# A change to a kernel

A Trainium2 kernel in raw Bass. Each change is traced through the code before it is run; then its result is given, and at the end why.

## The inputs

The reference program's inputs, by name, type and shape:

~~~text
x: float32 [2048, 256]
adj: float32 [2048, 2048]
L0_gnn_W: float32 [256, 256]
L0_gnn_b: float32 [256]
L0_ffn_w_rms1: float32 [256]
L0_ffn_w_rms2: float32 [256]
L0_ffn_W_in: float32 [256, 1024]
L0_ffn_conv_w: float32 [512, 1, 4]
L0_ffn_conv_b: float32 [512]
L0_ffn_W_x: float32 [512, 64]
L0_ffn_W_dt: float32 [32, 512]
L0_ffn_b_dt: float32 [512]
L0_ffn_A_log: float32 [512, 16]
L0_ffn_Dp: float32 [512]
L0_ffn_W_out: float32 [512, 256]
L0_ffn_W_gate: float32 [256, 8]
L0_ffn_W1: float32 [8, 256, 512]
L0_ffn_b1: float32 [8, 512]
L0_ffn_W2: float32 [8, 512, 256]
L0_ffn_b2: float32 [8, 256]
~~~

## The kernel

This version passes the check below. Parts that the changes do not touch are left out, as marked.

~~~python
import math
from contextlib import ExitStack
import concourse.bass as bass
from concourse import mybir
F32 = mybir.dt.float32
ALU = mybir.AluOpType
ACT = mybir.ActivationFunctionType
AX = mybir.AxisListType.X
P = 128
BLK = 512
EPS = 1e-5
SCAN_EPS = 1e-12
def await_ge(eng, sem, value):
    eng.wait_ge(sem, value)
    if not isinstance(value, int):
        eng.nop(nofuse=True)
class Steps:
    def __init__(self, eng, sem, start):
        self.eng, self.sem, self.n, self.start = eng, sem, 0, start
    def did(self, ins):
        ins.then_inc(self.sem, 1)
        self.n += 1
    def wait(self, back=0):
        await_ge(self.eng, self.sem, self.start + (self.n - back))
def build(nc, x, adj, gnn_w, gnn_b, w_rms1, w_rms2, w_in, conv_w, conv_b, w_x, w_dt, b_dt, a_log,
          d_skip, w_out, w_gate, w1, b1, w2, b2, out):
    L, D = x.shape
    DI = w_out.shape[0]
    NS = a_log.shape[1]
    DTR = w_dt.shape[0]
    NE = w_gate.shape[1]
    NT = L // P
    NB = L // BLK
    TB = BLK // P
    CD = D // P
    CI = DI // P
    XD = DTR + 2 * NS
    assert (CD, CI, TB, NB, NS, NE, XD) == (2, 4, 4, 4, 16, 8, 64)
    gnn_rows = nc.dram_tensor("gnn_rows", [L, D], F32, kind="Internal").ap()
    norm_rows = nc.dram_tensor("norm_rows", [L, D], F32, kind="Internal").ap()
    bc_rows = nc.dram_tensor("bc_rows", [2 * NS, L], F32, kind="Internal").ap()
# ... lines 42 to 44 left out
    with ctx:
        def sb(name, shape):
            return ctx.enter_context(nc.sbuf_tensor(name, shape, F32))
        def sem(name):
            return ctx.enter_context(nc.semaphore(name))
        arena = sb("arena", [P, NB, NT, BLK])
        U0, G0, D0, S0 = 0, CI, 2 * CI, 3 * CI
        low = sb("low", [P, 23040])
        def view(at, *dims):
            n = math.prod(dims)
            v = low[:, at:at + n]
            if len(dims) == 2:
                v = v.rearrange("p (a b) -> p a b", a=dims[0])
            elif len(dims) == 3:
                v = v.rearrange("p (a b c) -> p a b c", a=dims[0], b=dims[1])
            return v
# ... lines 61 to 68 left out
        stage = view(12288, CI, BLK + 4)
        xdbl = view(14400, BLK)
        win_sb = view(16384, CD, 2 * DI)
        wT = view(18432, CD, D)
        gb_bc = view(18944, D)
        wx_sb = view(19200, CI, XD)
        wdt_sb = view(19456, DI)
        wout_sb = view(21504, CI, D)
# ... lines 77 to 102 left out
        qr = sb("qr", [P, 2 * TB])
        qt = sb("qt", [P, 2 * TB])
        VECS = 2 * CD + 3 * CI + NE * CI
        vec_rows = sb("vec_rows", [VECS, P])
        vecs = sb("vecs", [P, VECS])
        w1c, w2c = vecs[:, 0:CD], vecs[:, CD:2 * CD]
        cb, bdt, dp = (vecs[:, 2 * CD + i * CI:2 * CD + (i + 1) * CI] for i in range(3))
        B1 = 2 * CD + 3 * CI
        cw = sb("cw", [P, CI, 4])
        amat = sb("amat", [P, CI, NS])
        ahalf = sb("ahalf", [P, CI, NS])
        carry = sb("carry", [P, CI, NS])
        tot = sb("tot", [P, CI, NB])
        suffix = sb("suffix", [P, CI, NB])
        eps_c = sb("eps_c", [P, 1])
        wg_sb = sb("wg_sb", [P, CD, NE])
        b2_sb = sb("b2_sb", [NE, D])
        ss = sb("ss", [P, TB])
        ssv = sb("ssv", [P, TB])
        r2 = sb("r2", [P, TB])
        r2t = sb("r2t", [P, TB])
        gw = sb("gw", [P, TB, 1 + NE])
        gmax = sb("gmax", [P, TB])
        gsum = sb("gsum", [P, TB])
        ps = ctx.enter_context(nc.psum_tensor("ps", [P, 8, BLK], F32))
        consts_loaded = sem("consts_loaded")
        x_loaded = sem("x_loaded")
        adj_loaded = [sem(f"adj_loaded{i}") for i in range(4)]
        pool_made = sem("pool_made")
        w_turned = sem("w_turned")
        w_kept = sem("w_kept")
        diag_added = sem("diag_added")
        row_summed = sem("row_summed")
        adj_turned = sem("adj_turned")
        adj_kept = sem("adj_kept")
        dve_a = sem("dve_a")
        act_a = sem("act_a")
        roots_a = sem("roots_a")
        z_made = sem("z_made")
        gcn_done = sem("gcn_done")
        gT_kept = sem("gT_kept")
        wmm_done = sem("wmm_done")
        q_made = sem("q_made")
        q_rooted = sem("q_rooted")
        dve_b = sem("dve_b")
        dve_d = sem("dve_d")
        x1_made = sem("x1_made")
        pre_made = sem("pre_made")
        normed_made = sem("normed_made")
        pre_turned = sem("pre_turned")
        preT_kept = sem("preT_kept")
        inproj_done = sem("inproj_done")
        inproj_used = sem("inproj_used")
        conv_done = sem("conv_done")
        u_made = sem("u_made")
        xdbl_done = sem("xdbl_done")
        xdbl_kept = sem("xdbl_kept")
        dt_done = sem("dt_done")
        act_soft = sem("act_soft")
        soft_made = sem("soft_made")
        dt_abs = sem("dt_abs")
# ... lines 164 to 166 left out
        phase_a = sem("phase_a")
        skip_made = sem("skip_made")
        r_made = sem("r_made")
        dve_r = sem("dve_r")
# ... lines 171 to 212 left out
        NP_CHUNK = NS * 2
        HEAD = 4
        BODY = 6
        STEPS = (NS - HEAD) // BODY
        SLOTS = 4
        assert (HEAD + STEPS * BODY, STEPS * SLOTS, BODY * 2) == (NS, NE, SLOTS * 3)
        NX = 2 + NE
        CONSTS = 16
        def xrow_block(k):
            return low[:, bass.ds(k * (TB * D), TB * D)].rearrange("p (t d) -> p t d", t=TB)
        @block.sync
        def _(sync):
            def const(to, of):
                sync.dma_start(to, of).then_inc(consts_loaded, 16)
            def load_adj(t, s, first):
                if not first:
                    await_ge(sync, row_summed, t - 3)
                    await_ge(sync, adj_turned, 4 * (t - 3))
                sync.dma_start(ring[:, s, :], adj_t[t, :, :]).then_inc(adj_loaded[s], 16)
# ... lines 232 to 254 left out
            def save(k):
                await_ge(sync, x1_made, k + 1)
                sync.dma_start(gnn_rows.rearrange("(k t p) d -> k p t d", p=P, t=TB)[k],
                               xrow_block(k)).then_inc(rows_saved, 16)
                await_ge(sync, normed_made, TB * (k + 1))
                sync.dma_start(norm_rows.rearrange("(k t p) d -> k p t d", p=P, t=TB)[k],
                               normed).then_inc(rows_saved, 16)
                await_ge(sync, xdbl_kept, k + 1)
                sync.dma_start(bc_rows.rearrange("n (k l) -> k n l", k=NB)[k],
                               xdbl[DTR:XD, :]).then_inc(bc_saved, 16)
            with sync.Fori(0, NB) as k:
                save(k)
            def load_bc(c, n, s, first):
                if not first:
                    await_ge(sync, bu_made, NP_CHUNK * c + 2 * (n - 1))
                    await_ge(sync, weighted, NP_CHUNK * c + 2 * (n - 1))
                    if isinstance(c, int) and (c == 0 or c == 1 and n < 2):
                        await_ge(sync, pool_weighted, NP_CHUNK * c + 2 * (n - 1))
                sync.dma_start(bc[:, s, :, :],
                               bc_rows.rearrange("(a n) (k l) -> k n a l", a=2, k=NB)[c, n]
                               .partition_broadcast(P)).then_inc(bc_loaded[s], 16)
            def load_rows(c):
                if not isinstance(c, int) or c > 0:
                    await_ge(sync, acc_made, TB * (NX * (c - 1) + 1))
                sync.dma_start(xm, norm_rows.rearrange("(k t p) d -> k p t d", p=P, t=TB)[c])\
                    .then_inc(normed_loaded, 16)
            def load_gnn(c):
                await_ge(sync, xm_turned, c + 1)
                sync.dma_start(xm, gnn_rows.rearrange("(k t p) d -> k p t d", p=P, t=TB)[c])\
                    .then_inc(gnn_loaded, 16)
            def store(c):
                await_ge(sync, acc_done, c + 1)
                sync.dma_start(out.rearrange("(k t p) d -> k p t d", p=P, t=TB)[c], acc)\
                    .then_inc(out_saved, 16)
            def head(c):
                for n in range(2):
                    load_bc(c, n, n, False)
                load_rows(c - 1)
                store(c - 2)
                for n in range(2, HEAD):
                    load_bc(c, n, n % 2, False)
            def rest(c):
                with sync.Fori(0, STEPS) as g:
                    for i in range(BODY):
                        load_bc(c, HEAD + BODY * g + i, i % 2, False)
# ... lines 300 to 312 left out
            rest(1)
            with sync.Fori(2, NB) as c:
                head(c)
                load_gnn(c - 1)
                rest(c)
            load_rows(NB - 1)
            store(NB - 2)
            load_gnn(NB - 1)
            store(NB - 1)
            await_ge(sync, out_saved, 16 * NB)
        @block.gpsimd
        def _(pool):
            pool.memset(ident[:, :], 0.0).then_inc(pool_made, 1)
            pool.wait_ge(pool_made, 1)
            pool.affine_select(out=ident[:, :], in_=ident[:, :], compare_op=ALU.not_equal, fill=1.0,
                               base=0, pattern=[[-1, P]], channel_multiplier=1).then_inc(pool_made, 1)
            pool.memset(ones, 1.0).then_inc(pool_made, 1)
            pool.memset(eps_c[:, :], EPS).then_inc(pool_made, 1)
            pool.memset(carry[:, :, :], 0.0).then_inc(pool_made, 1)
            pool.memset(gw[:, :, 0:1], 1.0).then_inc(pool_made, 1)
            pool.wait_ge(pool_made, 6)
            def add_eye(t, s, loaded):
                await_ge(pool, adj_loaded[s], 16 * loaded)
                d = ring[:, s, bass.ds(t * P, P)]
                pool.tensor_tensor(d, d, ident[:, :], ALU.add).then_inc(diag_added, 1)
            for s in range(4):
                add_eye(s, s, 1)
            with pool.Fori(1, NT // 4) as it:
                for s in range(4):
                    add_eye(4 * it + s, s, it + 1)
            await_ge(pool, diag_added, NT)
            pool.nop().then_inc(phase_a, 1)
            def b_times(c, n, s, hf, first):
                pair = NP_CHUNK * c + 2 * n + hf
                if hf == 0:
                    await_ge(pool, bc_loaded[s], 16 * (c * (NS // 2) + (n - s) // 2 + 1))
                if not first:
                    await_ge(pool, scanned, 2 * (pair - 1))
                pool.tensor_tensor(bu[:, hf, :, :],
                                   arena[:, c, S0 + 2 * hf:S0 + 2 * hf + 2, :],
                                   bc[:, s, 0:1, :].broadcast_to([P, 2, BLK]), ALU.mult)\
                    .then_inc(bu_made, 1)
            def add_up(c, n, hf):
                pair = NP_CHUNK * c + 2 * n + hf
                await_ge(pool, weighted, pair + 1)
                y = arena[:, c, U0 + 2 * hf:U0 + 2 * hf + 2, :]
                pool.tensor_tensor(y, y, yc[:, hf, :, :], ALU.add).then_inc(summed, 1)
            def weigh_half(n, s, hf):
                pair = 2 * n + hf
                await_ge(pool, lifted, pair + 1)
                if not isinstance(pair, int) or pair >= 2:
                    await_ge(pool, summed, pair - 1)
                pool.tensor_tensor(yc[:, hf, 1, :], gate[:, hf, 1, :], bc[:, s, 1, :], ALU.mult)\
                    .then_inc(pool_weighted, 1)
            def chunk_0():
                def state(n, s, last):
                    for hf in range(2):
                        weigh_half(n, s, hf)
                        if not last:
                            b_times(0, n + 1, 1 - s, hf, False)
                await_ge(pool, skip_made, 1)
                await_ge(pool, rows_saved, 32 * NB)
                for hf in range(2):
                    b_times(0, 0, 0, hf, True)
                pool.wait_ge(phase_a, 4)
                for s in range(2):
                    state(s, s, False)
                with pool.Fori(1, NS // 2 - 1) as g:
                    for s in range(2):
                        state(2 * g + s, s, False)
                for s in range(2):
                    state(NS - 2 + s, s, s == 1)
            def chunk(c, after_0):
                for hf in range(2):
                    b_times(c, 0, 0, hf, False)
                    if not after_0:
                        add_up(c - 1, NS - 1, hf)
                b_times(c, 1, 1, 0, False)
                if after_0:
                    pool.wait_ge(y0_kept, 2)
                gate_y(c - 1)
                add_up(c, 0, 0)
                b_times(c, 1, 1, 1, False)
                add_up(c, 0, 1)
                for n in range(2, 4):
                    for hf in range(2):
                        b_times(c, n, n % 2, hf, False)
                        add_up(c, n - 1, hf)
                make_base(c - 1)
                with pool.Fori(1, NS // 4) as g:
                    for n in range(4):
                        for hf in range(2):
                            b_times(c, 4 * g + n, n % 2, hf, False)
                            add_up(c, 4 * g + n - 1, hf)
            def gate_y(c):
                await_ge(pool, summed, NP_CHUNK * (c + 1))
                for m in range(0, CI, 2):
                    pool.tensor_tensor(yg[:, m:m + 2, :], arena[:, c, U0 + m:U0 + m + 2, :],
                                       arena[:, c, G0 + m:G0 + m + 2, :], ALU.mult)\
                        .then_inc(yg_made, 1)
            def make_base(c):
                await_ge(pool, gnn_loaded, 16 * (c + 1))
                pool.tensor_tensor(acc, acc, xm, ALU.add).then_inc(acc_made, TB)
            chunk_0()
            chunk(1, True)
            with pool.Fori(2, NB) as c:
                chunk(c, False)
            for hf in range(2):
                add_up(NB - 1, NS - 1, hf)
            make_base(NB - 1)
        @block.tensor
        def _(pe):
            pe.wait_ge(pool_made, 2)
            def turn_rows(t, s, first):
                pe.wait_ge(diag_added, t + 1)
                for b in range(4):
                    if not first:
                        pe.wait_ge(adj_kept, 4 * (t - 2) + b + 1)
                    for j in range(4):
                        ins = pe.transpose(ps[:, 4 * (s % 2) + b, j * P:(j + 1) * P],
                                           ring[:, s, (4 * b + j) * P:(4 * b + j + 1) * P], ident[:, :])
                    ins.then_inc(adj_turned, 1)
            for s in range(4):
                turn_rows(s, s, s < 2)
            with pe.Fori(1, NT // 4) as it:
                for s in range(4):
                    turn_rows(4 * it + s, s, False)
            S_, W_, T_, I_ = 0, 2, 4, 6
            def gcn(k, c, lo=0, hi=NT):
                for j in range(lo, hi):
                    if isinstance(k, int) and k == 0 and c == 0:
                        pe.wait_ge(z_made, j + 1)
                    ins = pe.matmul(ps[:, S_ + c, :], z[:, j, c * P:(c + 1) * P], arena[:, k, j, :],
                                    start=(j == 0), stop=(j == NT - 1))
                if hi == NT:
                    ins.then_inc(gcn_done, 1)
# ... lines 449 to 457 left out
            gcn(0, 1)
            pe.wait_ge(w_kept, 2)
            def in_proj(k, lo, hi):
                for m in range(lo, hi):
                    if m >= 2:
                        pe.wait_ge(inproj_used, 2 * CI * k + m - 1)
                    for c in range(CD):
                        ins = pe.matmul(ps[:, I_ + m % 2, :], win_sb[:, c, m * P:(m + 1) * P],
                                        preT[:, c, :], start=(c == 0), stop=(c == CD - 1))
                    ins.then_inc(inproj_done, 1)
            def block_a(k, first, last):
                for c in range(CD):
                    pe.wait_ge(gT_kept, 2 * k + c + 1)
                    for t in range(TB):
                        ins = pe.matmul(ps[:, W_ + t // 2, (t % 2) * D:(t % 2 + 1) * D],
                                        gT[:, c, t * P:(t + 1) * P], wT[:, c, :],
                                        start=(c == 0 and t % 2 == 0), stop=(c == CD - 1),
                                        skip_group_check=True)
                        if c == CD - 1:
                            ins.then_inc(wmm_done, 1)
                if not first:
                    pe.wait_ge(dt_relu, CI * k)
                    in_proj(k - 1, CI, 2 * CI)
                if not last:
                    gcn(k + 1, 0)
                for t in range(TB):
                    pe.wait_ge(pre_made, TB * k + t + 1)
                    if t == 0 and not first:
                        pe.wait_ge(dt_relu, CI * k)
                    for c in range(CD):
                        ins = pe.transpose(ps[:, T_ + c, t * P:(t + 1) * P],
                                           pre[:, t, c * P:(c + 1) * P], ident[:, :])
                ins.then_inc(pre_turned, 1)
                pe.wait_ge(preT_kept, 2 * (k + 1))
                in_proj(k, 0, CI)
                if last:
                    in_proj(k, CI, 2 * CI)
                else:
                    gcn(k + 1, 1, 0, NT // 2)
                for c in range(CI):
                    pe.wait_ge(u_made, CI * k + c + 1)
                    ins = pe.matmul(ps[0:XD, W_, :], wx_sb[:, c, :], arena[:, k, U0 + c, :],
                                    start=(c == 0), stop=(c == CI - 1))
                ins.then_inc(xdbl_done, 1)
                if not last:
                    gcn(k + 1, 1, NT // 2, 3 * NT // 4)
                pe.wait_ge(xdbl_kept, k + 1)
                for m in range(CI):
                    pe.matmul(ps[:, T_ + m, :], wdt_sb[0:DTR, m * P:(m + 1) * P], xdbl[0:DTR, :],
                              start=True, stop=True).then_inc(dt_done, 1)
                if not last:
                    gcn(k + 1, 1, 3 * NT // 4)
# ... lines 510 to 513 left out
            pe.wait_ge(dt_done, CI * NB)
            pe.nop().then_inc(phase_a, 1)
            pe.wait_ge(phase_a, 4)
            O_, M_ = 4, 6
# ... lines 518 to 571 left out
            def second_layer(c, e, s, half):
                if half == 0:
                    pe.wait_ge(silu_made, 3 * (NE * c + e + 1))
                    pe.wait_ge(w2_loaded[s], 16 * (c * (NE // 2) + (e - s) // 2 + 1))
                pe.wait_ge(acc_made, TB * (NX * c + 1 + e) + 2 * half + 2)
                for t in range(2 * half, 2 * half + 2):
                    for m in range(CI):
                        ins = pe.matmul(ps[:, O_ + half, (t % 2) * D:(t % 2 + 1) * D],
                                        hT[:, s, m, t * P:(t + 1) * P], w2_sb[:, s, m * D:(m + 1) * D],
                                        start=(m == 0 and t % 2 == 0), stop=(m == CI - 1),
                                        skip_group_check=True)
                    ins.then_inc(exp_done, 1)
            def layers(c, e, s):
                first_layer(c, e, s, 0)
                second_layer(c, e - 1, 1 - s, 0)
                first_layer(c, e, s, 1)
                second_layer(c, e - 1, 1 - s, 1)
            def experts(c):
                first_layer(c, 0, 0, 1)
                layers(c, 1, 1)
                with pe.Fori(1, NE // 2) as g:
                    for s in range(2):
                        layers(c, 2 * g + s, s)
                for half in range(2):
                    second_layer(c, NE - 1, 1, half)
            def sum_y(n, first, last):
                for hf in range(2):
                    pair = 2 * n + hf
                    pe.wait_ge(weighted, pair + 1)
                    pe.wait_ge(pool_weighted, pair + 1)
                    for j in range(2):
                        ins = pe.matmul(ps[:, 4 + 2 * hf + j, :], ident[:, :], yc[:, hf, j, :],
                                        start=first, stop=last)
                    ins.then_inc(summed, 1)
            sum_y(0, True, False)
            with pe.Fori(1, NS - 1) as n:
                sum_y(n, False, False)
            sum_y(NS - 1, False, True)
            prep(0, True)
            experts(0)
            with pe.Fori(1, NB) as c:
                prep(c, False)
                experts(c)
        @block.scalar
        def _(act):
            def keep_rows(t, s):
                blk = (t - s) // 4 if isinstance(t, int) else t_block
                for b in range(4):
                    await_ge(act, adj_turned, 4 * t + b + 1)
                    act.activation(arena[:, blk, 4 * b:4 * b + 4, s * P:(s + 1) * P],
                                   ps[:, 4 * (s % 2) + b, :].rearrange("p (j i) -> p j i", j=4),
                                   ACT.Copy).then_inc(adj_kept, 1)
            t_block = 0
            for s in range(4):
                keep_rows(s, s)
            act.wait_ge(pool_made, 6)
            act.wait_ge(dve_a, 1)
            act.activation(sb_[:, :], mv[:, :, 1], ACT.Sqrt, bias=eps_c[:, :]).then_inc(roots_a, 1)
            with act.Fori(1, NT // 4) as it:
                t_block = it
                for s in range(4):
                    keep_rows(4 * it + s, s)
            await_ge(act, row_summed, NT)
            act.activation(sa[:, :], rowsum[:, :], ACT.Sqrt).then_inc(roots_a, 1)
            act.wait_ge(w_turned, 1)
            act.activation(wT, ps[:, 6, :].rearrange("p (a n) -> p a n", a=CD), ACT.Copy)\
                .then_inc(w_kept, 1)
            act.activation(vecs[:, :], ps[:, 7, 0:VECS], ACT.Copy).then_inc(w_kept, 1)
            await_ge(act, consts_loaded, 16 * CONSTS)
            act.activation(amat[:, :, :], amat[:, :, :], ACT.Exp).then_inc(act_a, 1)
            act.wait_ge(act_a, 1)
            act.activation(ahalf[:, :, :], amat[:, :, :], ACT.Copy, scale=-0.5).then_inc(act_a, 1)
            act.wait_ge(act_a, 2)
            act.activation(amat[:, :, :], amat[:, :, :], ACT.Copy, scale=-1.0).then_inc(act_a, 1)
            S_, W_, T_, I_ = 0, 2, 4, 6
            def softplus(k):
                for m in range(CI):
                    await_ge(act, dt_done, CI * k + m + 1)
                    act.activation(arena[:, k, D0 + m, :], ps[:, T_ + m, :], ACT.Abs,
                                   bias=bdt[:, m:m + 1]).then_inc(dt_abs, 1)
            def softplus_rest(k):
                dl = arena[:, k, D0:D0 + CI, :]
                await_ge(act, dt_abs, CI * (k + 1))
                act.activation(dl, dl, ACT.Exp, scale=-1.0).then_inc(act_soft, 1)
                await_ge(act, act_soft, k + 1)
                act.activation(dl, dl, ACT.Ln, bias=1.0).then_inc(soft_made, 1)
            def gate_silu(k):
                for m in range(CI):
                    await_ge(act, inproj_done, 2 * CI * k + CI + m + 1)
                    act.activation(arena[:, k, G0 + m, :], ps[:, I_ + m % 2, :], ACT.Silu)\
                        .then_inc(inproj_used, 1)
            def block_a(k, first, last):
                if not first:
                    softplus(k - 1)
                await_ge(act, gcn_done, 2 * k + 1)
                if not first:
                    await_ge(act, wmm_done, TB * k)
                act.activation(gT[:, 0, :], ps[:, S_, :], ACT.Copy).then_inc(gT_kept, 1)
                if not first:
                    softplus_rest(k - 1)
                    gate_silu(k - 1)
                await_ge(act, q_made, k + 1)
                act.activation(qr[:, :], q[:, :], ACT.Sqrt).then_inc(q_rooted, 1)
                await_ge(act, pre_turned, k + 1)
                act.activation(preT[:, 0, :], ps[:, T_, :], ACT.Copy, scale=w1c[:, 0:1])\
                    .then_inc(preT_kept, 1)
                for m in range(CI):
                    await_ge(act, inproj_done, 2 * CI * k + m + 1)
                    if m == 0 and not first:
                        await_ge(act, conv_done, (CI + 1) * k + 1)
                    act.activation(stage[:, m, 3:3 + BLK], ps[:, I_ + m % 2, :], ACT.Copy)
                    act.activation(arena[:, k, U0 + m, :], ps[:, I_ + m % 2, :], ACT.Copy,
                                   scale=cw[:, m, 3:4]).then_inc(inproj_used, 1)
                if last:
                    gate_silu(k)
                for m in range(CI):
                    await_ge(act, conv_done, (CI + 1) * k + m + 2)
                    act.activation(arena[:, k, U0 + m, :], arena[:, k, U0 + m, :], ACT.Silu,
                                   bias=cb[:, m:m + 1]).then_inc(u_made, 1)
                await_ge(act, xdbl_done, k + 1)
                if not first:
                    await_ge(act, bc_saved, 16 * k)
                act.activation(xdbl[0:XD, :], ps[0:XD, W_, :], ACT.Copy).then_inc(xdbl_kept, 1)
            block_a(0, True, False)
            with act.Fori(1, NB - 1) as k:
                block_a(k, False, False)
            block_a(NB - 1, False, True)
            softplus(NB - 1)
            softplus_rest(NB - 1)
            await_ge(act, soft_made, NB)
            await_ge(act, xdbl_kept, NB)
            act.nop().then_inc(phase_a, 1)
            act.wait_ge(act_a, 3)
            def load_w1(e, s):
                act.dma_start(w1_sb[:, s, :].rearrange("p (a n) -> p a n", a=CD),
                              w1.rearrange("e (a p) n -> e p a n", p=P)[e]).then_inc(w1_loaded[s], 16)
            def load_w2(e, s):
                act.dma_start(w2_sb[:, s, :].rearrange("p (a n) -> p a n", a=CI),
                              w2.rearrange("e (a p) n -> e p a n", p=P)[e]).then_inc(w2_loaded[s], 16)
            def decay(c, n, hf, first):
                pair = NP_CHUNK * c + 2 * n + hf
                if not first:
                    await_ge(act, weighted, pair - 1)
                    if isinstance(c, int) and c == 0:
                        await_ge(act, pool_weighted, pair - 1)
                for m in range(2 * hf, 2 * hf + 2):
                    act.activation(ps[:, m, :], arena[:, c, D0 + m, :], ACT.Exp,
                                   scale=amat[:, m, bass.ds(n, 1)]).then_inc(a_made, 1)
            def tanh(c, n, hf):
                for m in range(2 * hf, 2 * hf + 2):
                    act.activation(gate[:, hf, m % 2, :], rsum[:, m, :], ACT.Tanh,
                                   scale=ahalf[:, m, bass.ds(n, 1)], bias=-0.5 * math.log(SCAN_EPS))\
                        .then_inc(gate_made, 1)
            def hidden(c, e, s, moved):
                count = NE * c + e
                for m in range(2, CI):
                    await_ge(act, hid_done, CI * count + m + 1)
                    act.activation(hT[:, s, m, :], ps[:, 6 + m % 2, :], ACT.Silu,
                                   bias=vecs[:, bass.ds(B1 + CI * e + m, 1)]).then_inc(silu_made, 1)
                await_ge(act, hid_read, count + 1)
                await_ge(act, hid_moved, count + 1)
                act.activation(hT[:, s, 0:moved, :], hT[:, s, 0:moved, :], ACT.Silu).then_inc(silu_made, 1)
            def start_expert(c, e, s, func):
                await_ge(act, hid_done, CI * (NE * c + e) + 2)
                load_w2(e, s)
                act.activation(hT[:, s, 1, :], ps[:, 7, :], func,
                               bias=vecs[:, bass.ds(B1 + CI * e + 1, 1)]).then_inc(hid_moved, 1)
            def squares(c):
                await_ge(act, v_made, c + 1)
                for t in range(TB):
                    act.activation(yg[:, t, 0:D], acc[:, t, :], ACT.Square, accum_out=ss[:, t:t + 1])\
                        .then_inc(ss_made, 1)
                await_ge(act, ss_made, TB * (c + 1))
                act.activation(r2[:, :], ss[:, :], ACT.Sqrt, scale=1.0 / D, bias=eps_c[:, :])\
                    .then_inc(ss_rooted, 1)
            def keep_xmT(c):
                await_ge(act, xm_turned, c + 1)
                act.activation(xmT[:, 0, :], ps[:, 6, :], ACT.Copy, scale=w2c[:, 0:1])\
                    .then_inc(xmT_kept, 1)
            def gate_exp(c):
                await_ge(act, logit_made, c + 1)
                act.activation(gw[:, :, 1:], gw[:, :, 1:], ACT.Exp).then_inc(gexp_made, 1)
            def chunk(c, first_chunk):
                if first_chunk:
                    act.wait_ge(skip_made, 1)
                else:
                    act.wait_ge(pool_weighted, NP_CHUNK)
                for hf in range(2):
                    decay(c, 0, hf, first_chunk)
                if first_chunk:
                    act.wait_ge(phase_a, 4)
                for q in range(2 * HEAD):
                    if q < 2:
                        await_ge(act, r_made, 2 * c + q + 1)
                    else:
                        decay(c, q // 2, q % 2, False)
                    tanh(c, q // 2, q % 2)
                    if not first_chunk:
                        if q == 4:
                            squares(c - 1)
                        elif q == 6:
                            keep_xmT(c - 1)
                        elif q == 7:
                            gate_exp(c - 1)
                with act.Fori(0, STEPS) as g:
                    for q in range(2 * BODY):
                        decay(c, HEAD + BODY * g + q // 2, q % 2, False)
                        tanh(c, HEAD + BODY * g + q // 2, q % 2)
                        if first_chunk:
                            continue
                        i = q // 3
                        e = SLOTS * g + i
                        if q % 3 == 0:
                            start_expert(c - 1, e, i % 2, ACT.Identity)
                        elif q % 3 == 2:
                            hidden(c - 1, e, i % 2, 2)
                            load_w1(e + 2 if i < 2 else SLOTS * (STEPS - 1 - g) + i - 2, i % 2)
            chunk(0, True)
            for s in range(2):
                load_w1(s, s)
            with act.Fori(1, NB) as c:
                chunk(c, False)
            c = NB - 1
# ... lines 795 to 797 left out
            def expert(e, s, more):
                start_expert(c, e, s, ACT.Silu)
                hidden(c, e, s, 1)
                if more:
                    load_w1(e + 2, s)
            with act.Fori(0, NE // 2 - 1) as g:
                for s in range(2):
                    expert(2 * g + s, s, True)
# ... lines 806 to 808 left out
        def _(dve):
            def newton(st, y, v, tmp):
                st.did(dve.tensor_tensor(tmp, y, y, ALU.mult))
                st.wait()
                st.did(dve.tensor_tensor(tmp, tmp, v, ALU.mult))
                st.wait()
                st.did(dve.tensor_scalar(tmp, tmp, -0.5, 1.5, ALU.mult, ALU.add))
                st.wait()
                st.did(dve.tensor_tensor(y, y, tmp, ALU.mult))
                st.wait()
            def sum_rows(t, s):
                await_ge(dve, diag_added, t + 1)
                dve.tensor_reduce(rowsum[:, bass.ds(t, 1)], ring[:, s, :], AX, ALU.add)\
                    .then_inc(row_summed, 1)
            def x_stats(lo, hi):
                for t in range(lo, hi):
                    dve.bn_stats(stats[:, t, :], xrow[:, t, :]).then_inc(dve_r, 1)
# ... lines 826 to 835 left out
            ins.then_inc(dve_a, 1)
            a = Steps(dve, dve_a, 0)
            a.n = 1
            a.wait()
            a.did(dve.tensor_scalar(sd_[:, :], mv[:, :, 1], EPS, None, ALU.add))
            dve.wait_ge(roots_a, 1)
            a.did(dve.reciprocal(zscale[:, :], sb_[:, :]))
            a.wait()
            newton(a, zscale[:, :], sd_[:, :], sc_[:, :])
            with dve.Fori(1, NT // 4) as it:
                for s in range(4):
                    sum_rows(4 * it + s, s)
            dve.wait_ge(roots_a, 2)
            await_ge(dve, row_summed, NT)
            a.did(dve.reciprocal(deg[:, :], sa[:, :]))
            a.wait()
            newton(a, deg[:, :], rowsum[:, :], sc_[:, :])
            a.did(dve.tensor_tensor(zscale[:, :], zscale[:, :], deg[:, :], ALU.mult))
            a.wait()
            for t in range(NT):
                dve.tensor_scalar(z[:, t, :], xrow[:, t, :], mv[:, t, 0:1], zscale[:, t:t + 1],
                                  ALU.subtract, ALU.mult).then_inc(z_made, 1)
            dve.memset(stage[:, :, 0:3], 0.0).then_inc(conv_done, 1)
            S_, W_, T_, I_ = 0, 2, 4, 6
            def relu(k):
                for m in range(CI):
                    await_ge(dve, dt_done, CI * k + m + 1)
                    await_ge(dve, dt_abs, CI * k + m + 1)
                    dve.tensor_scalar(arena[:, k, S0 + m, :], ps[:, T_ + m, :], bdt[:, m:m + 1], 0.0,
                                      ALU.add, ALU.max).then_inc(dt_relu, 1)
            def make_delta(k):
                st = Steps(dve, dve_d, k * STEPS_D)
                await_ge(dve, soft_made, k + 1)
                await_ge(dve, dt_relu, CI * (k + 1))
                for m in range(CI):
                    d = arena[:, k, D0 + m, :]
                    st.did(dve.scalar_tensor_tensor(d, arena[:, k, S0 + m, :], 1.0, d, ALU.mult,
                                                    ALU.add, accum_out=tot[:, m, bass.ds(k, 1)]))
                for m in range(CI):
                    st.wait(CI - 1)
                    st.did(dve.scalar_tensor_tensor(arena[:, k, S0 + m, :], arena[:, k, D0 + m, :],
                                                    0.5, arena[:, k, U0 + m, :], ALU.mult, ALU.mult))
                await_ge(dve, xdbl_done, k + 1)
                for m in range(CI):
                    st.wait(CI - 1)
                    u = arena[:, k, U0 + m, :]
                    st.did(dve.tensor_scalar(u, u, dp[:, m:m + 1], None, ALU.mult))
                st.wait()
                dve.nop().then_inc(skip_made, 1)
                return st.n
            def block_a(k, first):
                st = Steps(dve, dve_b, k * STEPS_A)
                if not first:
                    relu(k - 1)
                await_ge(dve, gcn_done, 2 * k + 2)
                await_ge(dve, gT_kept, 2 * k + 1)
                if not first:
                    await_ge(dve, wmm_done, TB * k)
                dve.tensor_copy(gT[:, 1, :], ps[:, S_ + 1, :]).then_inc(gT_kept, 1)
                if not first:
                    await_ge(dve, rows_saved, 32 * k)
                xb = xrow_block(k)
                for t in range(TB):
                    await_ge(dve, wmm_done, TB * k + 2 * (t // 2) + 2)
                    st.did(dve.scalar_tensor_tensor(
                        normed[:, t, :], ps[:, W_ + t // 2, (t % 2) * D:(t % 2 + 1) * D],
                        deg[:, bass.ds(TB * k + t, 1)], gb_bc, ALU.mult, ALU.add))
                for t in range(TB):
                    st.wait(TB - 1)
                    st.did(dve.scalar_tensor_tensor(
                        xb[:, t, :], normed[:, t, :], 0.0, xb[:, t, :], ALU.max, ALU.add))
                for t in range(TB):
                    st.wait(TB - 1)
                    st.did(dve.bn_stats(stats2[:, t, :], xb[:, t, :]))
                for t in range(TB):
                    st.wait(TB - 1)
                    st.did(dve.bn_aggr(mv2[:, t, :], stats2[:, t, :]))
                st.wait()
                st.did(dve.tensor_scalar(q[:, 0:TB], mv2[:, :, 1], EPS, None, ALU.add))
                st.wait()
                dve.scalar_tensor_tensor(q[:, TB:], q[:, 0:TB], EPS, mv2[:, :, 1], ALU.mult, ALU.add)\
                    .then_inc(q_made, 1)
                await_ge(dve, q_made, k + 1)
                dve.nop().then_inc(x1_made, 1)
                await_ge(dve, q_rooted, k + 1)
                st.did(dve.reciprocal(qr[:, :], qr[:, :]))
                st.wait()
                newton(st, qr[:, :], q[:, :], qt[:, :])
                for t in range(TB):
                    dve.tensor_scalar(pre[:, t, :], xb[:, t, :], mv2[:, t, 0:1],
                                      qr[:, TB + t:TB + t + 1], ALU.subtract, ALU.mult)\
                        .then_inc(pre_made, 1)
                for t in range(TB):
                    dve.tensor_scalar(normed[:, t, :], xb[:, t, :], mv2[:, t, 0:1], qr[:, t:t + 1],
                                      ALU.subtract, ALU.mult).then_inc(normed_made, 1)
                await_ge(dve, pre_turned, k + 1)
                dve.tensor_scalar(preT[:, 1, :], ps[:, T_ + 1, :], w1c[:, 1:2], None, ALU.mult)\
                    .then_inc(preT_kept, 1)
                for m0 in range(0, CI, 2):
                    for j in range(3):
                        for m in (m0, m0 + 1):
                            if j == 0:
                                await_ge(dve, inproj_used, 2 * CI * k + m + 1)
                            else:
                                st.wait(0 if j == 2 and m > m0 else 1)
                            o = arena[:, k, U0 + m, :]
                            ins = dve.scalar_tensor_tensor(o, stage[:, m, j:j + BLK],
                                                           cw[:, m, j:j + 1], o, ALU.mult, ALU.add)
                            if j < 2:
                                st.did(ins)
                            else:
                                ins.then_inc(conv_done, 1)
                await_ge(dve, conv_done, (CI + 1) * k + CI + 1)
                dve.tensor_copy(stage[:, :, 0:3], stage[:, :, BLK:BLK + 3]).then_inc(conv_done, 1)
                if not first:
                    make_delta(k - 1)
                return st.n
            STEPS_A = 4 * TB + 1 + 1 + 4 + 2 * CI
            STEPS_D = 3 * CI
            assert block_a(0, True) == STEPS_A
            with dve.Fori(1, NB) as k:
                block_a(k, False)
            relu(NB - 1)
            assert make_delta(NB - 1) == STEPS_D
            st = Steps(dve, dve_b, NB * STEPS_A)
            st.did(dve.memset(suffix[:, :, NB - 1], 0.0))
            for k in range(NB - 2, -1, -1):
                st.wait()
                st.did(dve.tensor_tensor(suffix[:, :, k], suffix[:, :, k + 1], tot[:, :, k + 1],
                                         ALU.add))
            st.wait()
            dve.nop().then_inc(phase_a, 1)
            dve.wait_ge(phase_a, 4)
            def make_r(c):
                dve.tensor_copy(gate_all, arena[:, c, D0:D0 + CI, :]).then_inc(dve_c, 1)
                dve.tensor_copy(rsum[:, :, BLK - 1:BLK], suffix[:, :, bass.ds(c, 1)])
                await_ge(dve, dve_c, c + 1)
                for m in range(CI):
                    ins = dve.tensor_tensor_scan(
                        rsum[:, m, 0:BLK - 1][:, ::-1], ones[:, 0:BLK - 1],
                        gate_all[:, m, 1:BLK][:, ::-1], suffix[:, m, bass.ds(c, 1)],
                        ALU.mult, ALU.add)
                    if m % 2:
                        ins.then_inc(r_made, 1)
            def scan(c, n, s, hf, j, first_chunk):
                pair = NP_CHUNK * c + 2 * n + hf
                if j == 0:
                    if hf == 0:
                        await_ge(dve, bc_loaded[s], 16 * (c * (NS // 2) + (n - s) // 2 + 1))
                        if not first_chunk:
                            await_ge(dve, carried, NP_CHUNK * (c - 1) + 2 * n + 2)
# ... lines 987 to 989 left out
                dve.tensor_tensor_scan(ps[:, m, :], ps[:, m, :], bu[:, hf, j, :],
                                       carry[:, m, bass.ds(n, 1)], ALU.mult, ALU.add)\
                    .then_inc(scanned, 1)
            def scans(c, n, s, hf, first_chunk):
                for j in range(2):
                    scan(c, n, s, hf, j, first_chunk)
            def keep_carry(c, n, hf):
                pair = NP_CHUNK * c + 2 * n + hf
                await_ge(dve, gate_made, 2 * pair + 2)
                await_ge(dve, scanned, 2 * pair + 2)
                dve.tensor_copy(carry[:, 2 * hf:2 * hf + 2, bass.ds(n, 1)],
                                ps[:, 2 * hf:2 * hf + 2, BLK - 1:BLK]).then_inc(carried, 1)
            def guard(c, n, hf):
                pair = NP_CHUNK * c + 2 * n + hf
                h = ps[:, 2 * hf:2 * hf + 2, :]
                await_ge(dve, carried, pair + 1)
                if isinstance(c, int) and c == 0:
                    dve.scalar_tensor_tensor(gate[:, hf, 1, :], gate[:, hf, 1, :], 1.0, h[:, 1, :],
                                             ALU.add, ALU.mult).then_inc(lifted, 1)
                    dve.scalar_tensor_tensor(h[:, 0, :], gate[:, hf, 0, :], 1.0, h[:, 0, :],
                                             ALU.add, ALU.mult).then_inc(guarded, 1)
                else:
                    dve.scalar_tensor_tensor(h, gate[:, hf, :, :], 1.0, h, ALU.add, ALU.mult)\
                        .then_inc(guarded, 1)
            def weigh(c, n, s, hf, first, tiles):
                pair = NP_CHUNK * c + 2 * n + hf
                await_ge(dve, guarded, pair + 1)
                if not first:
                    await_ge(dve, summed, pair - 1)
                dve.tensor_tensor(yc[:, hf, 0:tiles, :], ps[:, 2 * hf:2 * hf + tiles, :],
                                  bc[:, s, 1:2, :].broadcast_to([P, tiles, BLK]), ALU.mult)\
                    .then_inc(weighted, 1)
            def add_norm(c, stored):
                await_ge(dve, normed_loaded, 16 * (c + 1))
                await_ge(dve, mamba_done, c + 1)
                if stored:
                    await_ge(dve, out_saved, 16 * c)
                o = ps[:, 4:6, :].rearrange("p a (b d) -> p (a b) d", b=2)
                dve.tensor_tensor(acc, o, xm, ALU.add).then_inc(v_made, 1)
            def rms_norm(c):
                st = Steps(dve, dve_p, c * STEPS_P)
# ... lines 1031 to 1033 left out
                st.did(dve.reciprocal(r2[:, :], r2[:, :]))
                st.wait()
                newton(st, r2[:, :], ssv[:, :], r2t[:, :])
                await_ge(dve, v_made, c + 1)
# ... lines 1038 to 1041 left out
            def keep_xmT(c):
                await_ge(dve, xm_turned, c + 1)
                dve.tensor_scalar(xmT[:, 1, :], ps[:, 7, :], w2c[:, 1:2], None, ALU.mult)\
                    .then_inc(xmT_kept, 1)
            def gate_logits(c, at):
                st = Steps(dve, dve_p, c * STEPS_P)
                st.n = at
                await_ge(dve, gate_done, c + 1)
                lg = ps[:, 4, 0:TB * NE].rearrange("p (t e) -> p t e", t=TB)
                st.did(dve.tensor_reduce(gmax[:, :], lg, AX, ALU.max))
                st.wait()
                dve.tensor_tensor(gw[:, :, 1:], lg, gmax[:, :].unsqueeze(2).broadcast_to([P, TB, NE]),
                                  ALU.subtract).then_inc(logit_made, 1)
                return st.n
            def gate_weights(c, at):
# ... lines 1057 to 1059 left out
                st.did(dve.tensor_reduce(gsum[:, :], gw[:, :, 1:], AX, ALU.add))
                st.wait()
                st.did(dve.reciprocal(gsum[:, :], gsum[:, :]))
                st.wait()
                dve.tensor_tensor(gw[:, :, 1:], gw[:, :, 1:],
                                  gsum[:, :].unsqueeze(2).broadcast_to([P, TB, NE]), ALU.mult)\
# ... lines 1066 to 1069 left out
            def keep_hidden(c, e, s):
                await_ge(dve, hid_done, CI * (NE * c + e) + 1)
                dve.tensor_scalar(hT[:, s, 0, :], ps[:, 6, :], vecs[:, bass.ds(B1 + CI * e, 1)],
                                  None, ALU.add).then_inc(hid_read, 1)
            def await_mix(c, x, half):
                await_ge(dve, exp_done, TB * ((NE + 1) * c + x) + 2 * half + 2)
                await_ge(dve, acc_made, TB * (NX * c + x) + 2 * half + 2)
            def mix(c, x, t):
                dve.scalar_tensor_tensor(acc[:, t, :], ps[:, 4 + t // 2, (t % 2) * D:(t % 2 + 1) * D],
                                         gw[:, t, bass.ds(x, 1)], acc[:, t, :],
                                         ALU.mult, ALU.add).then_inc(acc_made, 1)
            def last_mix(c):
                for t in range(TB):
                    if t % 2 == 0:
                        await_mix(c, NE, t // 2)
                    mix(c, NE, t)
                await_ge(dve, acc_made, TB * NX * (c + 1))
                dve.nop().then_inc(acc_done, 1)
            def chunk(c, first_chunk, last_open):
                at = 0
# ... lines 1090 to 1149 left out
            STEPS_P = 6 + 1 + 2
# ... lines 1151 to 1155 left out
            for hf in range(2):
                await_ge(dve, summed, NP_CHUNK * c + 2 * (NS - 1) + hf + 1)
                dve.tensor_tensor(yg[:, 2 * hf:2 * hf + 2, :],
                                  arena[:, c, U0 + 2 * hf:U0 + 2 * hf + 2, :],
# ... lines 1160 to 1167 left out
            def expert(e, s):
                keep_hidden(c, e, s)
                for t in range(TB):
                    if t % 2 == 0:
                        await_mix(c, e, t // 2)
                    mix(c, e, t)
# ... lines 1174 to 1179 left out
_INS = ['x', 'adj', 'L0_gnn_W', 'L0_gnn_b', 'L0_ffn_w_rms1', 'L0_ffn_w_rms2', 'L0_ffn_W_in',
# ... lines 1181 to 1183 left out
def kernel(**inputs):
# ... lines 1185 to 1189 left out
    for name in _INS:
        a = np.ascontiguousarray(inputs[name])
        arrays[f"in_{name}"] = a
        args.append(nc.dram_tensor(f"in_{name}", a.shape, mybir.dt.from_np(a.dtype),
                                   kind="ExternalInput").ap())
    out = nc.dram_tensor("out_rows", inputs['x'].shape, F32, kind="ExternalOutput").ap()
# ... lines 1196 to 1199 left out
~~~

## The check

Each version is built for the chip and then run in the instruction-level simulator with its race detector on. The run must end, and the outputs must be finite and agree with the reference within bounds. A version can fail by a data race, a semaphore race, a deadlock, NaN or inf, wrong values, a read of memory that it has not written, or a refusal by the build. The simulator fills memory that was never written with NaN and refuses most reads of bytes that still belong to an earlier tile. The race detector takes semaphore waits and drains, with what follows from them, as order. Queue order serves between TensorE's matmuls and transposes, except in the row-tile case below; on another engine it does not order a compute instruction's write after an earlier compute instruction's read, whatever the distance. It also counts as data races, when nothing orders them, two engines on one PSUM bank and 32-partition quadrant, reads included; two matmuls from different row tiles of one tiling mode into one bank and quadrant; and two Pool instructions in which different Q7 cores both read or both write the same 16 partitions, the cores being counted from each operand's start partition. A wait on an engine's compute instruction covers its earlier compute instructions. Most reads of SBUF or PSUM bytes last written under another tensor's name are refused, padding included.

## Change 1, to the kernel above

~~~diff
--- before.py
+++ after.py
@@ -115,6 +115,7 @@
         tot = sb("tot", [P, CI, NB])
         suffix = sb("suffix", [P, CI, NB])
         eps_c = sb("eps_c", [P, 1])
+        halve_b = sb("halve_b", [XD, 1])
         wg_sb = sb("wg_sb", [P, CD, NE])
         b2_sb = sb("b2_sb", [NE, D])
         ss = sb("ss", [P, TB])
@@ -145,7 +146,8 @@
         q_made = sem("q_made")
         q_rooted = sem("q_rooted")
         dve_b = sem("dve_b")
-        dve_d = sem("dve_d")
+        delta_made = sem("delta_made")
+        pool_d = sem("pool_d")
         x1_made = sem("x1_made")
         pre_made = sem("pre_made")
         normed_made = sem("normed_made")
@@ -328,9 +330,12 @@
                                base=0, pattern=[[-1, P]], channel_multiplier=1).then_inc(pool_made, 1)
             pool.memset(ones, 1.0).then_inc(pool_made, 1)
             pool.memset(eps_c[:, :], EPS).then_inc(pool_made, 1)
+            pool.memset(halve_b[:, :], 1.0).then_inc(pool_made, 1)
             pool.memset(carry[:, :, :], 0.0).then_inc(pool_made, 1)
             pool.memset(gw[:, :, 0:1], 1.0).then_inc(pool_made, 1)
-            pool.wait_ge(pool_made, 6)
+            pool.wait_ge(pool_made, 7)
+            pool.memset(halve_b[DTR:DTR + NS, :], 0.5).then_inc(pool_made, 1)
+            pool.wait_ge(pool_made, 8)
             def add_eye(t, s, loaded):
                 await_ge(pool, adj_loaded[s], 16 * loaded)
                 d = ring[:, s, bass.ds(t * P, P)]
@@ -370,10 +375,11 @@
                         weigh_half(n, s, hf)
                         if not last:
                             b_times(0, n + 1, 1 - s, hf, False)
-                await_ge(pool, skip_made, 1)
                 await_ge(pool, rows_saved, 32 * NB)
                 for hf in range(2):
                     b_times(0, 0, 0, hf, True)
+                make_du(NB - 1)
+                await_ge(pool, skip_made, CI * NB)
                 pool.wait_ge(phase_a, 4)
                 for s in range(2):
                     state(s, s, False)
@@ -413,6 +419,22 @@
             def make_base(c):
                 await_ge(pool, gnn_loaded, 16 * (c + 1))
                 pool.tensor_tensor(acc, acc, xm, ALU.add).then_inc(acc_made, TB)
+            def make_du(k):
+                for m in range(0, CI, 2):
+                    await_ge(pool, delta_made, CI * k + m + 2)
+                    pool.tensor_tensor(arena[:, k, S0 + m:S0 + m + 2, :],
+                                       arena[:, k, D0 + m:D0 + m + 2, :],
+                                       arena[:, k, U0 + m:U0 + m + 2, :], ALU.mult).then_inc(pool_d, 1)
+                await_ge(pool, xdbl_done, k + 1)
+                await_ge(pool, pool_d, 2 * (k + 1))
+                for m in range(CI):
+                    u = arena[:, k, U0 + m, :]
+                    pool.tensor_scalar(u, u, dp[:, m:m + 1], None, ALU.mult).then_inc(skip_made, 1)
+            pool.wait_ge(w_kept, 2)
+            make_du(0)
+            with pool.Fori(1, NB - 1) as k:
+                make_du(k)
+            await_ge(pool, skip_made, CI * (NB - 1))
             chunk_0()
             chunk(1, True)
             with pool.Fori(2, NB) as c:
@@ -624,7 +646,7 @@
             t_block = 0
             for s in range(4):
                 keep_rows(s, s)
-            act.wait_ge(pool_made, 6)
+            act.wait_ge(pool_made, 8)
             act.wait_ge(dve_a, 1)
             act.activation(sb_[:, :], mv[:, :, 1], ACT.Sqrt, bias=eps_c[:, :]).then_inc(roots_a, 1)
             with act.Fori(1, NT // 4) as it:
@@ -691,7 +713,7 @@
                 await_ge(act, xdbl_done, k + 1)
                 if not first:
                     await_ge(act, bc_saved, 16 * k)
-                act.activation(xdbl[0:XD, :], ps[0:XD, W_, :], ACT.Copy).then_inc(xdbl_kept, 1)
+                act.activation(xdbl[0:XD, :], ps[0:XD, W_, :], ACT.Copy, scale=halve_b[:, :]).then_inc(xdbl_kept, 1)
             block_a(0, True, False)
             with act.Fori(1, NB - 1) as k:
                 block_a(k, False, False)
@@ -753,7 +775,7 @@
                 act.activation(gw[:, :, 1:], gw[:, :, 1:], ACT.Exp).then_inc(gexp_made, 1)
             def chunk(c, first_chunk):
                 if first_chunk:
-                    act.wait_ge(skip_made, 1)
+                    act.wait_ge(delta_made, CI)
                 else:
                     act.wait_ge(pool_weighted, NP_CHUNK)
                 for hf in range(2):
@@ -864,25 +886,13 @@
                     dve.tensor_scalar(arena[:, k, S0 + m, :], ps[:, T_ + m, :], bdt[:, m:m + 1], 0.0,
                                       ALU.add, ALU.max).then_inc(dt_relu, 1)
             def make_delta(k):
-                st = Steps(dve, dve_d, k * STEPS_D)
                 await_ge(dve, soft_made, k + 1)
                 await_ge(dve, dt_relu, CI * (k + 1))
                 for m in range(CI):
                     d = arena[:, k, D0 + m, :]
-                    st.did(dve.scalar_tensor_tensor(d, arena[:, k, S0 + m, :], 1.0, d, ALU.mult,
-                                                    ALU.add, accum_out=tot[:, m, bass.ds(k, 1)]))
-                for m in range(CI):
-                    st.wait(CI - 1)
-                    st.did(dve.scalar_tensor_tensor(arena[:, k, S0 + m, :], arena[:, k, D0 + m, :],
-                                                    0.5, arena[:, k, U0 + m, :], ALU.mult, ALU.mult))
-                await_ge(dve, xdbl_done, k + 1)
-                for m in range(CI):
-                    st.wait(CI - 1)
-                    u = arena[:, k, U0 + m, :]
-                    st.did(dve.tensor_scalar(u, u, dp[:, m:m + 1], None, ALU.mult))
-                st.wait()
-                dve.nop().then_inc(skip_made, 1)
-                return st.n
+                    dve.scalar_tensor_tensor(d, arena[:, k, S0 + m, :], 1.0, d, ALU.mult, ALU.add,
+                                             accum_out=tot[:, m, bass.ds(k, 1)])\
+                        .then_inc(delta_made, 1)
             def block_a(k, first):
                 st = Steps(dve, dve_b, k * STEPS_A)
                 if not first:
@@ -951,12 +961,12 @@
                     make_delta(k - 1)
                 return st.n
             STEPS_A = 4 * TB + 1 + 1 + 4 + 2 * CI
-            STEPS_D = 3 * CI
             assert block_a(0, True) == STEPS_A
             with dve.Fori(1, NB) as k:
                 block_a(k, False)
             relu(NB - 1)
-            assert make_delta(NB - 1) == STEPS_D
+            make_delta(NB - 1)
+            await_ge(dve, delta_made, CI * NB)
             st = Steps(dve, dve_b, NB * STEPS_A)
             st.did(dve.memset(suffix[:, :, NB - 1], 0.0))
             for k in range(NB - 2, -1, -1):
~~~

### Trace

1. The diff in order.
 - `halve_b` is a new SBUF tensor [64, 1].
 - Semaphore `dve_d` goes; `delta_made` and `pool_d` come.
 - Pool's setup gains a memset of `halve_b` to 1.0, `wait_ge(pool_made, 7)`, a memset of rows 32..47 to 0.5, and a wait for 8.
 - `chunk_0` loses `skip_made >= 1` and gains `make_du(NB - 1)` and `skip_made >= 16`.
 - `make_du` is new on Pool: it writes arena S0 and U0 and reads D0, U0 and `dp`. Calls for k = 0, 1, 2 precede `chunk_0`.
 - ScalarE waits for `pool_made` 8, scales `xdbl` by `halve_b`, and waits for `delta_made` 4 before its first decay.
 - VectorE's `make_delta` keeps only the delta instruction. `STEPS_D` goes, and `delta_made >= 16` stands before `suffix`.

2. `pool_made` by hand: ident memset 1, affine_select 2, ones 3, eps_c 4, halve_b 5, carry 6, gw 7, half memset 8. TensorE's wait for 2 still means a finished `ident`. Could the two `halve_b` memsets race? The first starts at partition 0, so core 2 writes partitions 32..47. The second starts at 32, so core 0, counted from the operand's start, writes them. The Trainium skill's GPSIMD page says consecutive Pool instructions are no barrier between cores. `pool.wait_ge(pool_made, 7)` stands between them and orders the pair; the wait for 8 separates the later Pool work.

3. `halve_b` as an operand: `scale=halve_b[:, :]` is [64, 1] fp32 in SBUF against 64 output partitions. Both start at partition 0, the form of a per-partition scale. ScalarE passed `pool_made >= 8` long before `block_a(0)`, so all 64 rows are written under that name. The tensor adds four bytes of data per partition, so growth is small.

4. Does the factor land on the right rows? DTR = 32, NS = 16, XD = 64. Rows 0..31 feed the dt matmul with scale 1. Rows 32..47 go to `bc_rows` rows 0..15, which are a = 0, the half that `b_times` reads as `bc[:, s, 0:1, :]`. Rows 48..63 are a = 1, read by `weigh`, scale 1. Formerly S0 = 0.5·delta·u times B; now S0 = delta·u times 0.5·B. The product is the same.

5. `make_du(0)`, m = 0: `await_ge(pool, delta_made, 2)` means deltas 0 and 1 are finished; m = 2 waits for 4. For k = 1 the targets are 6 and 8, and for k = 3 they are 14 and 16. VectorE increments once per m, four per k, so every target matches. The Pool write to S0+m, S0+m+1 follows VectorE's read of S0 in those delta instructions, and relu's earlier write is covered as well.

6. Is U0 finished when Pool reads it? The last writer is ScalarE's Silu (`u_made`). VectorE's delta for k waited on `soft_made >= k + 1`, and that ScalarE instruction comes after the Silu of block k in ScalarE's program. A wait on an engine's compute instruction covers its earlier compute instructions, and the order passes through `delta_made`. The convolution's VectorE writes to U0 precede the delta too. The read is ordered.

7. The U0 write `tensor_scalar(u, u, dp...)`: TensorE's reads of U0 end at `xdbl_done`, waited for at k + 1. Pool's own reads of U0 end at `pool_d` 2(k + 1), waited for as well: 2 for k = 0, 4 for k = 1, 8 for k = 3. The operand `dp` lies in `vecs`, which ScalarE writes with the second `w_kept` increment; `pool.wait_ge(w_kept, 2)` comes before the first call. All operands are fp32 SBUF with no PSUM, so Pool may touch them.

8. Does `b_times(0, 0, 0, hf, True)` find S0 of chunk 0? `await_ge(pool, skip_made, 12)` precedes `chunk_0`, and every skip of blocks 0..2 follows their `pool_d`. `rows_saved` is still waited for before the `bu` write. Chunk 3's S0 and U0 are covered by `skip_made >= 16` before the first `state`.

9. Other readers of U0: Pool's `add_up` comes later on the same engine, after that wait. For chunk 0, part of VectorE's `chunk` is left out, but its sums depend on `summed`, from TensorE after `pool_weighted`, from Pool after `skip_made >= 16`. That chain reaches the skip writes. The final `yg` reads wait for `summed` from Pool.

10. D0 readers: ScalarE's first `decay` reads D0+0..3 of chunk 0 after `delta_made >= 4`, all four. It writes banks 0..3 before `phase_a`. Their former users are finished: `gcn_done`, VectorE's bank 1 and normed reads before `q_made`, and `xdbl_done`; the old skip wait supplied none of these for the last block. Later chunks come after `phase_a >= 4`, where VectorE's increment follows its wait for `delta_made >= 16`. `make_r` follows it too.

11. Which orders went with `dve_d`? The old final wait also drained VectorE at each block's end. Could the next block overwrite something still being read? Before `make_delta`, `await_ge(dve, conv_done, 5k + 5)` covers every earlier VectorE read of `q`, `qr`, `mv2`, `stats2` and `normed`. Only the three-column `stage` copy and four deltas follow. The copy's source is overwritten by ScalarE after `conv_done` 5(k + 1) + 1. VectorE's next read of `stage[:, m, 0:3]` follows `inproj_used`, whose ScalarE program waited for that copy at m = 0. The next `relu` writes another block's S0. `tot` is read only after `delta_made >= 16`.

12. The removed `xdbl_done` wait protected VectorE's U0 write, which moved to Pool together with its wait. VectorE writes no bank here, and `preT` writes follow `pre_turned`.

13. Could Pool's early `phase_a` increment release a reuse under `make_du`? It touches only arena S0, D0, U0 and `vecs`. The printed consumers of arena after the phase read D0 or G0, or come through the chains above.

14. A cycle? Pool waits for VectorE deltas, ScalarE softplus and TensorE dt, none of which waits for Pool after `diag_added` in the printed lines. `make_du(3)` needs `delta_made` 16, which VectorE reaches before its `phase_a` wait. ScalarE and TensorE give their `phase_a` increments without Pool's product. Sync's first `bc` loads are left out, but `make_du(0..2)` needs none of them.

15. The riskiest new access is Pool's in-place write to U0, closed by `await_ge(pool, xdbl_done, k + 1)` with `await_ge(pool, pool_d, 2 * (k + 1))`; the dropped VectorE drain is covered by the `conv_done` wait. No fault stands on the printed lines, so the forecast is a pass, with the left-out lines as the residue of doubt.

Verdict before the run: it passes the check (chance of passing: 87 in 100).

### Result

The version passed the check.

## Why change 1 passed

A near version failed with a data race:

~~~text
RaceCondition: Serialization hazard (Pool instruction with Q7 core 0 writing SBUF partitions 32-47 then Pool instruction with Q7 core 2 writing SBUF partitions 32-47): the earlier instruction is Pool instruction #11 and engine Pool is only synchronized with Pool instructions through #10 when the current instruction issues; two Q7 cores both reading, or both writing, the same 16 SBUF partitions at the same time can corrupt data and hang the Pool engine (seen on trn2 hardware). Make the Pool engine wait for the earlier instruction's completion before it issues the current one.
Earlier instruction:
[cut]
~~~

From that version to this one:

~~~diff
--- before.py
+++ after.py
@@ -332,8 +332,8 @@
             pool.memset(eps_c[:, :], EPS).then_inc(pool_made, 1)
             pool.memset(halve_b[:, :], 1.0).then_inc(pool_made, 1)
-            pool.wait_ge(pool_made, 5)
-            pool.memset(halve_b[DTR:DTR + NS, :], 0.5).then_inc(pool_made, 1)
             pool.memset(carry[:, :, :], 0.0).then_inc(pool_made, 1)
             pool.memset(gw[:, :, 0:1], 1.0).then_inc(pool_made, 1)
+            pool.wait_ge(pool_made, 7)
+            pool.memset(halve_b[DTR:DTR + NS, :], 0.5).then_inc(pool_made, 1)
             pool.wait_ge(pool_made, 8)
             def add_eye(t, s, loaded):
@@ -380,4 +380,5 @@
                     b_times(0, 0, 0, hf, True)
                 make_du(NB - 1)
+                await_ge(pool, skip_made, CI * NB)
                 pool.wait_ge(phase_a, 4)
                 for s in range(2):
~~~

The change could most easily have broken at Pool's partial memset `pool.memset(halve_b[DTR:DTR + NS, :], 0.5)`. It starts at partition 32, so core 0 writes partitions 32..47. The memsets of `halve_b`, `carry` and `gw` start at partition 0, so for them core 2 serves those partitions.

The rule comes from the message and the check: two Pool instructions in which different cores write the same 16 partitions need a completion wait or an explicit drain between them.

In this version `pool.wait_ge(pool_made, 7)` puts all three of these memsets before the partial one. `pool.wait_ge(pool_made, 8)` then holds the later `add_eye` work behind it.

The near version waited for 5, which did cover the first `halve_b` memset, but issued the `carry` memset directly after the partial one. The message has core 0 first and core 2 second, with Pool synchronized only through #10, the instruction before the earlier one. The earlier one is the partial memset, the only Pool instruction printed whose operand starts at partition 32, and the `carry` memset is the first to follow it. The repair also adds a wait for `skip_made` 16 before the first `state`, which does not concern this pair.

The values hold as well. The 0.5 removed from `make_delta` returns on `xdbl` rows 32..47, the B rows that `b_times` reads.

On a chip. No chip run of this version is shown, and a pass in the simulator leaves that open.

The trace in hindsight. The forecast was right. Step 2 decided the place that broke nearby: it counted `pool_made` to 8, named core 2 against core 0 on partitions 32..47, and gave the waits for 7 and 8 as separators before and after. Recounted: DTR = 32 and NS = 16 give rows 32..47; `delta_made` targets are 2 and 4, then 14 and 16 for k = 3; `skip_made` is 12 before `chunk_0` and 16 before the first `state`. Steps 9 and 14 rested partly on left-out lines of VectorE's `chunk` and sync's loads. The pass settles those doubts for the simulator. Step 15 ranked the U0 write as riskier; its two waits stand.

To carry over. When a Pool instruction is added on an operand that starts at another partition than its neighbours' operands, count the Q7 cores from each start partition, and check for a completion wait both before it and after it.
